# Pacing of the gpsimd queue's indirect row scatters in the first expert layer's routing and expert phases

A Trainium2 kernel in raw Bass, reviewed for correctness before it was run.

## The reference

~~~python
import numpy as np
import jax
import jax.numpy as jnp
def _softmax(x, axis=-1):
    return jax.nn.softmax(x, axis=axis)
def _gelu(x):
    return jax.nn.gelu(x, approximate=True)
def _silu(x):
    return jax.nn.silu(x)
def _sigmoid(x):
    return jax.nn.sigmoid(x)
def _layernorm(x, axis=-1, eps=1e-05):
    m = jnp.mean(x, axis=axis, keepdims=True)
    v = jnp.var(x, axis=axis, keepdims=True)
    return (x - m) / jnp.sqrt(v + eps)
def _scatter_add(tgt, idx, src, axis=0):
    return tgt.at[idx].add(src)
def _segment_sum(src, seg, n):
    return jax.ops.segment_sum(src, seg, n)
kernel_name = 'mk_seq_preln_d2_jaxref_r8_b7c2e4'
def setup_inputs(seed: int=0):
    np.random.seed(seed)
    _w = jnp.asarray
    def _L0_attn_setup():
        import jax, jax.numpy as jnp
        import numpy as np
        B, T = (4, 256)
        D_MODEL = 128
        N_HEADS = 8
        HEAD_DIM = 32
        KV_LRANK = 64
        def _orthogonalize_per_head(w):
            chunks = w.reshape(N_HEADS, HEAD_DIM, D_MODEL)
            def ns(m):
                A = m @ m.T
                Bm = 1.5 * jnp.eye(HEAD_DIM, dtype=m.dtype) - 0.5 * A
                return Bm @ m
            return jax.vmap(ns)(chunks).reshape(w.shape)
        key = jax.random.key(seed)
        ks = jax.random.split(key, 6)
        def lin(k, out_dim, in_dim):
            bound = 1.0 / np.sqrt(in_dim)
            return jax.random.uniform(k, (out_dim, in_dim), jnp.float32, -bound, bound)
        Wq = _orthogonalize_per_head(lin(ks[0], N_HEADS * HEAD_DIM, D_MODEL))
        return {'x': jax.random.normal(ks[1], (B, T, D_MODEL), jnp.float32), 'Wq': Wq, 'Wkv_down': lin(ks[2], KV_LRANK, D_MODEL), 'Wk_up': lin(ks[3], N_HEADS * HEAD_DIM, KV_LRANK), 'Wv_up': lin(ks[4], N_HEADS * HEAD_DIM, KV_LRANK), 'Wo': lin(ks[5], D_MODEL, N_HEADS * HEAD_DIM)}
    _L0_attn_in = _L0_attn_setup()
    def _L0_ffn_setup():
        import jax, jax.numpy as jnp
        import numpy as np
        B, S, D, E, F = (2, 128, 128, 14, 256)
        key = jax.random.key(seed)
        k0, k1, k2, k3 = jax.random.split(key, 4)
        h = jax.random.normal(k0, (B, S, D), jnp.float32)
        gate_w = jax.random.normal(k1, (E, D), jnp.float32) * 0.02
        w1 = jax.random.normal(k2, (E, D, F), jnp.float32) * (1.0 / np.sqrt(D).astype(np.float32))
        b1 = jnp.zeros((E, F), jnp.float32)
        w2 = jax.random.normal(k3, (E, F, D), jnp.float32) * (1.0 / np.sqrt(F).astype(np.float32))
        b2 = jnp.zeros((E, D), jnp.float32)
        return {'h': h, 'gate_w': gate_w, 'w1': w1, 'b1': b1, 'w2': w2, 'b2': b2}
    _L0_ffn_in = _L0_ffn_setup()
    def _L1_attn_setup():
        import jax, jax.numpy as jnp
        import numpy as np
        D_MODEL = 128
        N_HEADS = 16
        HEAD_DIM = D_MODEL // N_HEADS
        EPS = 1e-06
        def _feature_map(t):
            return jax.nn.relu(t) + EPS
        key = jax.random.key(seed)
        ks = jax.random.split(key, 5)
        b, s = (2, 256)
        x = jax.random.normal(ks[0], (b, s, D_MODEL), dtype=jnp.float32)
        scale = 1.0 / np.sqrt(D_MODEL)
        Wq = jax.random.normal(ks[1], (D_MODEL, D_MODEL), dtype=jnp.float32) * scale
        Wk = jax.random.normal(ks[2], (D_MODEL, D_MODEL), dtype=jnp.float32) * scale
        Wv = jax.random.normal(ks[3], (D_MODEL, D_MODEL), dtype=jnp.float32) * scale
        Wo = jax.random.normal(ks[4], (D_MODEL, D_MODEL), dtype=jnp.float32) * scale
        return {'x': x, 'Wq': Wq, 'Wk': Wk, 'Wv': Wv, 'Wo': Wo}
    _L1_attn_in = _L1_attn_setup()
    def _L1_ffn_setup():
        import math
        import jax, jax.numpy as jnp
        import numpy as np
        D_MODEL = 128
        D_FF = 512
        N_EXPERTS = 8
        CAPACITY_FACTOR = 1.25
        L, B = (64, 8)
        def _route(tokens, router_w):
            T = tokens.shape[0]
            E = router_w.shape[0]
            capacity = int(math.ceil(T / E * CAPACITY_FACTOR))
            logits = tokens @ router_w.T
            probs = jax.nn.softmax(logits, axis=-1)
            top1_idx = jnp.argmax(probs, axis=-1)
            top1_prob = jnp.max(probs, axis=-1)
            order = jnp.lexsort((-top1_prob, top1_idx))
            sorted_e = top1_idx[order]
            counts = jnp.bincount(top1_idx, length=E)
            start = jnp.cumsum(counts) - counts
            pos_in_group = jnp.arange(T) - start[sorted_e]
            keep_sorted = pos_in_group < capacity
            keep = jnp.zeros((T,), bool).at[order].set(keep_sorted)
            return jnp.where(keep, top1_idx, 0).astype(jnp.int32)
        key = jax.random.key(seed)
        ks = jax.random.split(key, 6)
        s_in = 1.0 / math.sqrt(D_MODEL)
        s_ff = 1.0 / math.sqrt(D_FF)
        return {'x': jax.random.normal(ks[0], (L, B, D_MODEL), dtype=jnp.float32), 'router_w': jax.random.uniform(ks[1], (N_EXPERTS, D_MODEL), minval=-s_in, maxval=s_in), 'W1': jax.random.uniform(ks[2], (N_EXPERTS, D_MODEL, D_FF), minval=-s_in, maxval=s_in), 'b1': jax.random.uniform(ks[3], (N_EXPERTS, D_FF), minval=-s_in, maxval=s_in), 'W2': jax.random.uniform(ks[4], (N_EXPERTS, D_FF, D_MODEL), minval=-s_ff, maxval=s_ff), 'b2': jax.random.uniform(ks[5], (N_EXPERTS, D_MODEL), minval=-s_ff, maxval=s_ff)}
    _L1_ffn_in = _L1_ffn_setup()
    _d = {'L0_attn_x': _L0_attn_in['x'], 'L0_attn_Wq': _L0_attn_in['Wq'], 'L0_attn_Wkv_down': _L0_attn_in['Wkv_down'], 'L0_attn_Wk_up': _L0_attn_in['Wk_up'], 'L0_attn_Wv_up': _L0_attn_in['Wv_up'], 'L0_attn_Wo': _L0_attn_in['Wo'], 'L0_ffn_gate_w': _L0_ffn_in['gate_w'], 'L0_ffn_w1': _L0_ffn_in['w1'], 'L0_ffn_b1': _L0_ffn_in['b1'], 'L0_ffn_w2': _L0_ffn_in['w2'], 'L0_ffn_b2': _L0_ffn_in['b2'], 'L1_attn_Wq': _L1_attn_in['Wq'], 'L1_attn_Wk': _L1_attn_in['Wk'], 'L1_attn_Wv': _L1_attn_in['Wv'], 'L1_attn_Wo': _L1_attn_in['Wo'], 'L1_ffn_router_w': _L1_ffn_in['router_w'], 'L1_ffn_W1': _L1_ffn_in['W1'], 'L1_ffn_b1': _L1_ffn_in['b1'], 'L1_ffn_W2': _L1_ffn_in['W2'], 'L1_ffn_b2': _L1_ffn_in['b2']}
    _x0 = _d['L0_attn_x']
    _d['L0_attn_x'] = jax.random.normal(jax.random.fold_in(jax.random.key(seed), 1), (8, 1024, 128), dtype=_x0.dtype)
    del _x0
    return _d
def reference(L0_attn_x, L0_attn_Wq, L0_attn_Wkv_down, L0_attn_Wk_up, L0_attn_Wv_up, L0_attn_Wo, L0_ffn_gate_w, L0_ffn_w1, L0_ffn_b1, L0_ffn_w2, L0_ffn_b2, L1_attn_Wq, L1_attn_Wk, L1_attn_Wv, L1_attn_Wo, L1_ffn_router_w, L1_ffn_W1, L1_ffn_b1, L1_ffn_W2, L1_ffn_b2):
    def _L0_attn_ref(x, Wq, Wkv_down, Wk_up, Wv_up, Wo):
        import jax, jax.numpy as jnp
        import numpy as np
        B, T = (4, 256)
        D_MODEL = 128
        N_HEADS = 8
        HEAD_DIM = 32
        KV_LRANK = 64
        def _orthogonalize_per_head(w):
            chunks = w.reshape(N_HEADS, HEAD_DIM, D_MODEL)
            def ns(m):
                A = m @ m.T
                Bm = 1.5 * jnp.eye(HEAD_DIM, dtype=m.dtype) - 0.5 * A
                return Bm @ m
            return jax.vmap(ns)(chunks).reshape(w.shape)
        b, t, _ = x.shape
        q = (x @ Wq.T).reshape(b, t, N_HEADS, HEAD_DIM)
        kv_latent = x @ Wkv_down.T
        k = (kv_latent @ Wk_up.T).reshape(b, t, N_HEADS, HEAD_DIM)
        v = (kv_latent @ Wv_up.T).reshape(b, t, N_HEADS, HEAD_DIM)
        scale = HEAD_DIM ** (-0.5)
        scores = jnp.einsum('bqhd,bkhd->bhqk', q, k) * scale
        attn = jax.nn.softmax(scores, axis=-1)
        out = jnp.einsum('bhqk,bkhd->bqhd', attn, v)
        out = out.reshape(b, t, N_HEADS * HEAD_DIM)
        return out @ Wo.T
    def _L0_ffn_ref(h, gate_w, w1, b1, w2, b2):
        import jax, jax.numpy as jnp
        import numpy as np
        B, S, D, E, F = (2, 128, 128, 14, 256)
        Bb, Ss, Dd = h.shape
        x = h.reshape(Bb * Ss, Dd)
        logits = x @ gate_w.T
        probs = jax.nn.softmax(logits, axis=-1)
        top2_p, top2_i = jax.lax.top_k(probs, 2)
        w = top2_p / jnp.maximum(top2_p.sum(-1, keepdims=True), 1e-10)
        hh = jnp.einsum('nd,edf->nef', x, w1) + b1
        hh = jax.nn.gelu(hh, approximate=False)
        all_out = jnp.einsum('nef,efd->ned', hh, w2) + b2
        n = jnp.arange(x.shape[0])
        out0 = all_out[n, top2_i[:, 0]]
        out1 = all_out[n, top2_i[:, 1]]
        moe_out = w[:, 0:1] * out0 + w[:, 1:2] * out1
        result = jnp.clip(x + moe_out, -100.0, 100.0).reshape(Bb, Ss, Dd)
        return result
    def _L1_attn_ref(x, Wq, Wk, Wv, Wo):
        import jax, jax.numpy as jnp
        import numpy as np
        D_MODEL = 128
        N_HEADS = 16
        HEAD_DIM = D_MODEL // N_HEADS
        EPS = 1e-06
        def _feature_map(t):
            return jax.nn.relu(t) + EPS
        b, s, _ = x.shape
        q = (x @ Wq.T).reshape(b, s, N_HEADS, HEAD_DIM)
        k = (x @ Wk.T).reshape(b, s, N_HEADS, HEAD_DIM)
        v = (x @ Wv.T).reshape(b, s, N_HEADS, HEAD_DIM)
        q = _feature_map(q).transpose(0, 2, 1, 3)
        k = _feature_map(k).transpose(0, 2, 1, 3)
        v = v.transpose(0, 2, 1, 3)
        kv = jnp.einsum('bhsd,bhsm->bhsdm', k, v)
        kv_cum = jnp.cumsum(kv, axis=2)
        out = jnp.einsum('bhsd,bhsdm->bhsm', q, kv_cum)
        k_cum = jnp.cumsum(k, axis=2)
        z = 1.0 / (jnp.einsum('bhsd,bhsd->bhs', q, k_cum) + EPS)
        out = out * z[..., None]
        out = out.transpose(0, 2, 1, 3).reshape(b, s, D_MODEL)
        return out @ Wo.T
    def _L1_ffn_ref(x, router_w, W1, b1, W2, b2):
        import math
        import jax, jax.numpy as jnp
        import numpy as np
        D_MODEL = 128
        D_FF = 512
        N_EXPERTS = 8
        CAPACITY_FACTOR = 1.25
        L, B = (64, 8)
        def _route(tokens, router_w):
            T = tokens.shape[0]
            E = router_w.shape[0]
            capacity = int(math.ceil(T / E * CAPACITY_FACTOR))
            logits = tokens @ router_w.T
            probs = jax.nn.softmax(logits, axis=-1)
            top1_idx = jnp.argmax(probs, axis=-1)
            top1_prob = jnp.max(probs, axis=-1)
            order = jnp.lexsort((-top1_prob, top1_idx))
            sorted_e = top1_idx[order]
            counts = jnp.bincount(top1_idx, length=E)
            start = jnp.cumsum(counts) - counts
            pos_in_group = jnp.arange(T) - start[sorted_e]
            keep_sorted = pos_in_group < capacity
            keep = jnp.zeros((T,), bool).at[order].set(keep_sorted)
            return jnp.where(keep, top1_idx, 0).astype(jnp.int32)
        Lx, Bx, D = x.shape
        T = Lx * Bx
        E = router_w.shape[0]
        tokens = x.reshape(T, D)
        final_e = _route(tokens, router_w)
        out = jnp.zeros_like(tokens)
        for e in range(E):
            h = jax.nn.relu(tokens @ W1[e] + b1[e])
            y = h @ W2[e] + b2[e]
            out = out + jnp.where((final_e == e)[:, None], y, 0.0)
        return out.reshape(Lx, Bx, D)
    x = L0_attn_x
    x = x + _L0_attn_ref(_layernorm(x, axis=-1), L0_attn_Wq, L0_attn_Wkv_down, L0_attn_Wk_up, L0_attn_Wv_up, L0_attn_Wo)
    x = x + _L0_ffn_ref(_layernorm(x, axis=-1), L0_ffn_gate_w, L0_ffn_w1, L0_ffn_b1, L0_ffn_w2, L0_ffn_b2)
    x = x + _L1_attn_ref(_layernorm(x, axis=-1), L1_attn_Wq, L1_attn_Wk, L1_attn_Wv, L1_attn_Wo)
    x = x + _L1_ffn_ref(_layernorm(x, axis=-1), L1_ffn_router_w, L1_ffn_W1, L1_ffn_b1, L1_ffn_W2, L1_ffn_b2)
    return x
_drawn_inputs = setup_inputs
def setup_inputs(seed=0):
    import zlib
    import numpy as np
    out = dict(_drawn_inputs(seed))
    spreads = {'L0_ffn_b1': (0.0, 0.1), 'L0_ffn_b2': (0.0, 0.1)}
    factors = {'L1_ffn_b1': 5.535, 'L1_ffn_b2': 4.466}
    for name, (base, spread) in spreads.items():
        noise = np.random.default_rng([zlib.crc32(name.encode()), seed]).standard_normal(out[name].shape)
        drawn = base * np.exp(spread * noise) if base else spread * noise
        out[name] = jnp.asarray(drawn.astype(out[name].dtype))
    for name, factor in factors.items():
        out[name] = (out[name] * factor).astype(out[name].dtype)
    return out
~~~

## The kernel before

This version passed the check below.

Parts that the change does not touch are left out, as marked.

~~~python
from contextlib import ExitStack
import concourse.bass as bass
from concourse import mybir
F32 = mybir.dt.float32
BF16 = mybir.dt.bfloat16
F16 = mybir.dt.float16
I32 = mybir.dt.int32
U32 = mybir.dt.uint32
ALU = mybir.AluOpType
ACT = mybir.ActivationFunctionType
AX = mybir.AxisListType
P = 128
B, T, D = 8, 1024, 128
NTOK = B * T
TILES = NTOK // P
G = 4
GT = G * P
GROUPS = TILES // G
H0, DH0, LR = 8, 32, 64
HW0 = H0 * DH0
UNITS = B * H0
KT = T // P
HALF = 512
SCALE = float(DH0) ** -0.5
F16_BOUND = 2.0 ** 12
MAX_UNIT = 2.0 ** 14
# ... lines 27 to 30 left out
BT = 256
REGION = NTOK + BT
LN_EPS = 1e-5
FEAT_EPS = 1e-6
# ... lines 35 to 46 left out
def semaphores(ctx, nc, prefix, odd):
# ... lines 48 to 50 left out
    def sem(name):
        held.append(nc.alloc_semaphore(f"{prefix}_{name}", num=next(ids)))
# ... lines 53 to 76 left out
def project(nc, c, X, x_in, w, q2, k2, v0, ESCALE):
    with ExitStack() as ctx:
        def sb(name, shape, dt=F32):
            return ctx.enter_context(nc.sbuf_tensor(name, shape, dt))
# ... lines 81 to 92 left out
        p_xT = ctx.enter_context(nc.psum_tensor("pj_pxT", [P, GT], F32))
        p_lat = ctx.enter_context(nc.psum_tensor("pj_plat", [P, GT], F32))
        p_qk = ctx.enter_context(nc.psum_tensor("pj_pqk", [P, 4, GT], F32))
        p_v = ctx.enter_context(nc.psum_tensor("pj_pv", [P, G, HW0], F32))
# ... lines 97 to 311 left out
SLOTS = 4
TURN = 5
SCORES = 2 * KT
RING = SCORES + 1
SCORE_BANKS = tuple(i % 3 for i in range(SLOTS * SCORES - 4)) + (0, 1, 0, 2)
MAX_BANKS = tuple(i % 3 for i in range(SLOTS * RING))
def last_use(banks, i):
    return next(d for d in range(1, len(banks)) if banks[i - d] == banks[i])
POOL_SUMS = (1, 2, 3, 4)
HALF_SUM = 5
SUMS = len(POOL_SUMS) + 1
def attend(nc, c, q2, k2, v0, o0, inv0, W0, w, ESCALE, wo, wg, oT):
    with ExitStack() as ctx:
        def sb(name, shape, dt=F32):
            return ctx.enter_context(nc.sbuf_tensor(name, shape, dt))
        sem = semaphores(ctx, nc, "at", True)
        KA, KB = 3 * DH0, 3 * DH0 + 2
        Q = T // 4
# ... lines 330 to 340 left out
        p_s = [ctx.enter_context(nc.psum_tensor(f"p_s{i}", [P, HALF], F32)) for i in range(3)]
        p_m = [ctx.enter_context(nc.psum_tensor(f"p_m{i}", [P, HALF], F32)) for i in range(3)]
        p_o = [ctx.enter_context(nc.psum_tensor(f"p_o{i}", [P, 2, Q], F32)) for i in range(2)]
# ... lines 344 to 354 left out
        LOADS, LAST = 5, UNITS // SLOTS - 1
# ... lines 356 to 402 left out
        def _(sp):
# ... lines 404 to 409 left out
            W = row_width(F0)
# ... lines 411 to 676 left out
def block_table(nc, dve, c, count, experts, blocks, tabs, done, n0):
# ... lines 678 to 682 left out
    R = NTOK // BT
# ... lines 684 to 707 left out
SOONER = 5
SURE = (SOONER * T * 2 - E0 * (BT - 1) + BT - 1) // BT
def early_first(nc, dve, c, count, soon, blocks, tabs, temps, MARKS, JUMPS, done, n0):
# ... lines 711 to 715 left out
    R, E = NTOK // BT, E0
# ... lines 717 to 754 left out
TAIL_STEPS = 2
def tables(ctx, nc, name, choices, experts):
# ... lines 757 to 759 left out
    tabs = {n: ctx.enter_context(nc.sbuf_tensor(f"{name}_{n}", [P, w], F32)) for n, w in wide.items()}
    for n, w in (("row", blocks), ("expert", blocks), ("tail", experts)):
        tabs[n] = ctx.enter_context(nc.sbuf_tensor(f"{name}_{n}", [P, w], I32))
    return tabs
def zero_surplus(eng, xs, zeros, experts, surplus, out):
    for n in range(surplus):
        rows = slice(experts * REGION + n * BT, experts * REGION + (n + 1) * BT)
        eng.dma_start(xs[rows, :].rearrange("(p t) d -> p t d", p=P), zeros(n)).then_inc(out, 16)
def zero_tails(eng, xs, zeros, tabs, which, experts, out):
    for e in which:
        row = eng.value_load(tabs["tail"][0:1, e:e + 1], min_val=0, max_val=experts * REGION - BT)
        eng.dma_start(xs[bass.ds(row, BT), :].rearrange("(p t) d -> p t d", p=P), zeros(e)).then_inc(out, 16)
def scatter_rows(pool, xs, SLOT, XN, t, k):
    return pool.indirect_dma_start(xs[:, :], bass.IndirectOffsetOnAxis(ap=SLOT[:, 2 * t + k:2 * t + k + 1], axis=0),
                                   XN[:, t * D:(t + 1) * D], None)
def route2(nc, c, X, XN, GATE, SLOT, MARKS, JUMPS, tabs, o0, xs, wo, wg, oT):
    with ExitStack() as ctx:
        def sb(name, shape, dt=F32):
            return ctx.enter_context(nc.sbuf_tensor(f"r2_{name}", shape, dt))
        sem = semaphores(ctx, nc, "r2", False)
        def ps(name, shape):
            return ctx.enter_context(nc.psum_tensor(f"r2_{name}", shape, F32))
        ST = KT
        oT = oT + [sb(f"oT{i}", [P, 2, GT]) for i in range(2, 4)]
        stats, mv = [sb(f"stats{i}", [P, ST, 6]) for i in range(2)], [sb(f"mv{i}", [P, ST, 2]) for i in range(2)]
        rstd, shift = [sb(f"rstd{i}", [P, ST]) for i in range(2)], [sb(f"shift{i}", [P, ST]) for i in range(2)]
        xT = [sb(f"xT{i}", [P, GT]) for i in range(2)]
        top, totals, sums, prob = sb("top", [P, ST]), sb("totals", [P, TILES]), sb("sums", [P, TILES]), sb("prob", [P, ST, E0])
        best, at = sb("best", [P, ST, 8]), sb("at", [P, ST, 8], U32)
        hot, both, placed = sb("hot", [P, 2, ST, E0]), sb("both", [P, ST, E0]), sb("placed", [P, 2, ST, E0])
        now, start, base = sb("now", [P, E0]), sb("start", [P, E0]), sb("base", [P, E0])
        soon, zeros = sb("soon", [P, E0]), sb("zeros", [P, BT // P, D])
# ... lines 792 to 796 left out
        p_g, p_pos = ps("p_g", [P, 512]), ps("p_pos", [P, 512])
        gate_ps = p_g[:, 0:ST * E0].rearrange("p (t e) -> p t e", e=E0)
        pos_ps = p_pos[:, 0:(ST + 1) * E0].rearrange("p (t e) -> p t e", e=E0)
        (y_d, x_d, stats_d, var_d, root_d, rstd_d, xn_d, pxT_d, xT_d, gate_d, top_d, shift_d, exp_d,
         choice, best_d, hot_d, pos_d, pos_read, base_d, places, slot_d, gates_d, tabs_d, zeros_d, set_d,
# ... lines 802 to 806 left out
        oT_in = [sem(f"oT_in{i}") for i in range(4)]
        rows_out = [sem(f"rows_out{i}") for i in range(2)]
        block = ctx.enter_context(nc.Block())
        def from_first(eng, sem, value):
# ... lines 811 to 815 left out
        def _(sp):
# ... lines 817 to 823 left out
            sp.wait_ge(zeros_d, 1)
            zero_surplus(sp, xs, lambda n: zeros[:, :, :], E0, surplus_of(2, E0), surplus_out)
            sp.wait_ge(tabs_d, 1 + TAIL_STEPS)
            zero_tails(sp, xs, lambda e: zeros[:, :, :], tabs, range(0, E0 // 2), E0, tails_out[0])
            sp.wait_ge(surplus_out, surplus_of(2, E0) * 16)
            sp.wait_ge(tails_out[0], E0 // 2 * 16)
        @block.tensor
        def _(pe):
# ... lines 832 to 854 left out
            def ranks(b):
# ... lines 856 to 858 left out
                from_first(pe, base_d, b)
                nc.tensor.matmul(pos_ps, c["ident"][:, :], base[:, :].unsqueeze(1).broadcast_to([P, ST + 1, E0]),
                                 start=True, stop=False, skip_group_check=True)
                nc.tensor.matmul(pos_ps[:, 0:ST, :], c["stri"][:, :], both[:, :, :], start=False, stop=False, skip_group_check=True)
                for t in range(ST):
                    mm = nc.tensor.matmul(pos_ps[:, t + 1:ST + 1, :], c["ones"][:, :], both[:, t:t + 1, :].broadcast_to([P, ST - t, E0]),
                                          start=False, stop=(t == ST - 1), skip_group_check=True)
                mm.then_inc(pos_d, 1)
            for b in range(2):
# ... lines 868 to 879 left out
        def _(act):
# ... lines 881 to 896 left out
            def keep_bests(b):
                act.wait_ge(choice, 2 * b + 2)
                nc.scalar.copy(GATE[:, b * ST * 2:(b + 1) * ST * 2].rearrange("p (t k) -> p t k", k=2), best[:, :, 0:2]).then_inc(gates_d, 1)
            roots(0)
            for i in range(2):
# ... lines 902 to 911 left out
            act.wait_ge(tabs_d, 1 + TAIL_STEPS)
            zero_tails(act, xs, lambda e: zeros[:, :, :], tabs, range(E0 // 2, E0), E0, tails_out[1])
            act.wait_ge(tails_out[1], (E0 - E0 // 2) * 16)
        @block.vector
        def _(dve):
# ... lines 917 to 928 left out
                if i == 1:
                    dve.wait_ge(stats_d, 2 * n + 2)
                    from_first(dve, xn_d, 2 * b - 2)
                    nc.vector.tensor_scalar(rstd[k][:, :], mv[k][:, :, 1], LN_EPS, None, ALU.add).then_inc(var_d, 1)
            def scales(b):
                k = b % 2
                dve.wait_ge(root_d, b + 1)
                nc.vector.reciprocal(rstd[k][:, :], rstd[k][:, :]).then_inc(rstd_d, 1)
                dve.wait_ge(rstd_d, 2 * b + 1)
                nc.vector.scalar_tensor_tensor(out=shift[k][:, :], in0=mv[k][:, :, 0], scalar=-1.0, in1=rstd[k][:, :],
                                               op0=ALU.mult, op1=ALU.mult).then_inc(rstd_d, 1)
            def shift_logits(b):
                dve.wait_ge(gate_d, 2 * b + 2)
                nc.vector.tensor_reduce(top[:, :], gate_ps, AX.X, ALU.max).then_inc(top_d, 1)
                dve.wait_ge(top_d, b + 1)
                nc.vector.tensor_tensor(prob[:, :, :], gate_ps, top[:, :].unsqueeze(2).broadcast_to([P, ST, E0]),
                                        ALU.subtract).then_inc(shift_d, 1)
            def best_two(b):
                dve.wait_ge(exp_d, b + 1)
                from_first(dve, gates_d, b)
                for t in range(ST):
                    last = nc.vector.max(best[:, t, :], prob[:, t, :])
                last.then_inc(choice, 1)
                nc.vector.tensor_reduce(totals[:, b * ST:(b + 1) * ST], prob[:, :, :], AX.X, ALU.add).then_inc(choice, 1)
            def find_experts(b):
                dve.wait_ge(choice, 2 * b + 1)
                for t in range(ST):
                    last = nc.vector.max_index(at[:, t, :], best[:, t, :], prob[:, t, :])
                last.then_inc(best_d, 1)
            def mark_experts(b):
                dve.wait_ge(best_d, 2 * b + 1)
                for k in range(2):
                    last = nc.vector.scalar_tensor_tensor(out=hot[:, k, :, :], in0=at[:, :, k].unsqueeze(2).broadcast_to([P, ST, E0]), scalar=1.0,
                                                          in1=c["iota"][:, 0:E0].unsqueeze(1).broadcast_to([P, ST, E0]),
                                                          op0=ALU.mult, op1=ALU.is_equal)
                last.then_inc(best_d, 1)
                dve.wait_ge(best_d, 2 * b + 2)
                from_first(dve, pos_d, b)
                nc.vector.tensor_tensor(both[:, :, :], hot[:, 0, :, :], hot[:, 1, :, :], ALU.add).then_inc(hot_d, 1)
            def find_slots(b):
                dve.wait_ge(pos_d, b + 1)
                nc.vector.tensor_tensor(placed[:, :, :, :], hot[:, :, :, :],
                                        pos_ps[:, 0:ST, :].unsqueeze(1).broadcast_to([P, 2, ST, E0]), ALU.mult).then_inc(pos_read, 1)
                nc.vector.tensor_copy(base[:, :], pos_ps[:, ST, :]).then_inc(base_d, 1)
                if b == SOONER - 1:
                    nc.vector.tensor_tensor(soon[:, :], pos_ps[:, ST, :], start[:, :], ALU.subtract).then_inc(soon_d, 1)
                dve.wait_ge(pos_read, b + 1)
                nc.vector.tensor_reduce(tabs["slotf"][:, b * ST * 2:(b + 1) * ST * 2].rearrange("p (t k) -> p k t", k=2), placed[:, :, :, :],
                                        AX.X, ALU.add).then_inc(places, 1)
                dve.wait_ge(places, b + 1)
                nc.vector.tensor_copy(SLOT[:, b * ST * 2:(b + 1) * ST * 2], tabs["slotf"][:, b * ST * 2:(b + 1) * ST * 2]).then_inc(slot_d, 1)
            def gates():
                pairs = GATE[:, :].rearrange("p (t k) -> p t k", k=2)
                dve.wait_ge(gates_d, B)
                dve.wait_ge(choice, 2 * B)
                nc.vector.reciprocal(totals[:, :], totals[:, :]).then_inc(gates_d, 1)
                dve.wait_ge(gates_d, B + 1)
                nc.vector.tensor_tensor(pairs, pairs, totals[:, :].unsqueeze(2).broadcast_to([P, TILES, 2]), ALU.mult).then_inc(gates_d, 1)
                dve.wait_ge(gates_d, B + 2)
                nc.vector.tensor_tensor(sums[:, :], pairs[:, :, 0], pairs[:, :, 1], ALU.add).then_inc(gates_d, 1)
                dve.wait_ge(gates_d, B + 3)
                nc.vector.tensor_scalar(sums[:, :], sums[:, :], 1e-10, None, ALU.max).then_inc(gates_d, 1)
                dve.wait_ge(gates_d, B + 4)
                nc.vector.reciprocal(sums[:, :], sums[:, :]).then_inc(gates_d, 1)
                dve.wait_ge(gates_d, B + 5)
                nc.vector.tensor_tensor(pairs, pairs, sums[:, :].unsqueeze(2).broadcast_to([P, TILES, 2]), ALU.mult)
            nc.vector.tensor_scalar(start[:, :], c["iota"][:, 0:E0], float(REGION), None, ALU.mult).then_inc(set_d, 1)
            nc.vector.tensor_scalar(base[:, :], c["iota"][:, 0:E0], float(REGION), None, ALU.mult).then_inc(set_d, 1)
            nc.vector.memset(zeros[:, :, :], 0.0).then_inc(zeros_d, 1)
            for i in range(2):
                add_attention(0, i)
            scales(0)
            for i in range(2):
                add_attention(1, i)
            for b in range(B):
                shift_logits(b)
                best_two(b)
                if b + 1 < B:
                    scales(b + 1)
                find_experts(b)
                mark_experts(b)
                if b + 2 < B:
                    for i in range(2):
                        add_attention(b + 2, i)
                if b == B - 1:
                    gates()
                find_slots(b)
            dve.wait_ge(set_d, 2)
            dve.wait_ge(base_d, B)
            nc.vector.tensor_tensor(now[:, :], base[:, :], start[:, :], ALU.subtract).then_inc(tabs_d, 1)
            dve.wait_ge(tabs_d, 1)
            dve.wait_ge(soon_d, 1)
            early_first(nc, dve, c, now[:, :], soon[:, :], blocks, tabs, temps, MARKS, JUMPS, tabs_d, 1)
            dve.wait_ge(slot_d, B)
        @block.gpsimd
        def _(pool):
            for b in range(SOONER):
                apart(pool, slot_d, b + 1, passed)
                for t in range(b * ST, (b + 1) * ST):
                    for k in range(2):
                        scatter_rows(pool, xs, SLOT, XN, t, k).then_inc(rows_out[b % 2], 16)
            for i in range(2):
                pool.wait_ge(rows_out[i], len(range(i, SOONER, 2)) * ST * 2 * 16)
def experts(nc, c, name, odd, E, F, act_fn, tabs, blocks, surplus, weights, xs, ys, named, rest=None):
    with ExitStack() as ctx:
        def sb(n, shape, dt=F32):
            return ctx.enter_context(nc.sbuf_tensor(f"{name}_{n}", shape, dt))
        sem = semaphores(ctx, nc, name, odd)
        def ps(n, shape):
            return ctx.enter_context(nc.psum_tensor(f"{name}_{n}", shape, F32))
        AHEAD = 4
        NF, NT = F // P, BT // P
        W = row_width(F)
        wb = [sb(f"w{i}", [P, W + D]) for i in range(AHEAD)]
        w1, b1 = [t[:, 0:F] for t in wb], [t[:, F:F + NF] for t in wb]
        w2 = [t[:, F + NF:W].rearrange("p (f d) -> p f d", f=NF) for t in wb]
        b2 = [t[:, W:W + D] for t in wb]
        xb = [sb(f"xb{i}", [P, NT, D + named * (D + 1)]) for i in range(AHEAD)]
        row_of = [sb(f"row_of{i}", [P, NT], I32) for i in range(AHEAD)]
        y = [sb(f"y{i}", [P, NT, D]) for i in range(AHEAD)]
        xT = [sb(f"xT{i}", [P, BT]) for i in range(2)]
        h = [sb(f"h{i}", [P, NF, BT]) for i in range(2)]
        p_xT = [ps(f"p_xT{i}", [P, 512]) for i in range(2)]
        p_h = [ps(f"p_h{i}", [P, max(NF, 2), BT]) for i in range(2)]
        p_y = [ps(f"p_y{i}", [P, 512]) for i in range(2)]
        rows_in = [sem(f"rows_in{i}") for i in range(AHEAD)]
        y_out = [sem(f"y_out{i}") for i in range(AHEAD)]
        pxT_d, xT_d, ph_d, h_d, py_d, plus_d, y_d, sent, taken, passed = (
            sem(n) for n in ("pxT", "xT", "ph", "h", "py", "plus", "y", "sent", "taken", "passed"))
        late_out, moved_d = [sem(f"late_out{i}") for i in range(2)], sem("moved")
        above = sb("above", [P, 2 * KT, 2 * E0 - 1]) if rest else None
        PH0 = PY0 = 2
        Y0 = SENT0 = AHEAD
        block = ctx.enter_context(nc.Block())
        def turn(pe, j, s, q):
            pe.wait_ge(rows_in[s], (q + 1) * 16)
            for t in range(NT):
                mm = nc.tensor.transpose(p_xT[s % 2][:, t * P:(t + 1) * P], xb[s][:, t, 0:D], c["ident"][:, :])
            mm.then_inc(pxT_d, 1)
        def hidden(pe, j, s, q):
            pe.wait_ge(taken, j + 1)
            pe.wait_ge(xT_d, j + 1)
            for f in range(NF):
                mm = nc.tensor.matmul(p_h[s % 2][:, f, :], w1[s][:, f * P:(f + 1) * P], xT[s % 2][:, :], start=True, stop=True)
            mm.then_inc(ph_d, 1)
        def outputs(pe, j, s, q):
            pe.wait_ge(h_d, j + 1)
            pe.wait_ge(y_d, Y0 + j - 1)
            for t in range(NT):
                for f in range(NF):
                    mm = nc.tensor.matmul(p_y[s % 2][:, t * P:(t + 1) * P], h[s % 2][:, f, t * P:(t + 1) * P], w2[s][:, f, :],
                                          start=(f == 0), stop=(f == NF - 1))
            mm.then_inc(py_d, 1)
        def copy_turned(dve, j, s, q):
            dve.wait_ge(pxT_d, j + 1)
            dve.wait_ge(ph_d, PH0 + j - 1)
            nc.vector.tensor_copy(xT[s % 2][:, :], p_xT[s % 2][:, 0:BT]).then_inc(xT_d, 1)
        def activate(act, j, s, q):
            act.wait_ge(ph_d, PH0 + j + 1)
            act.wait_ge(py_d, PY0 + j - 1)
            for f in range(NF):
                last = nc.scalar.activation(h[s % 2][:, f, :], p_h[s % 2][:, f, :], act_fn, bias=b1[s][:, f:f + 1])
            last.then_inc(h_d, 1)
        def add_bias(dve, j, s, q):
            if named:
                apart(dve, sent, SENT0 + j - AHEAD + 1, passed)
            else:
                apart(dve, y_out[s], 1 + q * 16, passed)
            out_of = p_y[s % 2][:, 0:BT].rearrange("p (t d) -> p t d", t=NT)
            if named:
                dve.wait_ge(rows_in[s], (q + 1) * 16)
                dve.wait_ge(taken, j + 1)
                nc.vector.tensor_copy(row_of[s][:, :], xb[s][:, :, D])
                nc.vector.tensor_tensor(y[s][:, :, :], xb[s][:, :, D + 1:2 * D + 1],
                                        b2[s].unsqueeze(1).broadcast_to([P, NT, D]), ALU.add).then_inc(plus_d, 1)
                apart(dve, py_d, PY0 + j + 1, passed)
                dve.wait_ge(plus_d, j + 1)
                nc.vector.tensor_tensor(y[s][:, :, :], out_of, y[s][:, :, :], ALU.add).then_inc(y_d, 1)
            else:
                dve.wait_ge(py_d, PY0 + j + 1)
                nc.vector.tensor_tensor(y[s][:, :, :], out_of, b2[s].unsqueeze(1).broadcast_to([P, NT, D]), ALU.add).then_inc(y_d, 1)
        def load(sp, j, s, q):
            row = sp.value_load(tabs["row"][0:1, bass.ds(j, 1)], min_val=0, max_val=E * REGION + surplus * BT - BT)
            sp.dma_start(xb[s][:, :, :], xs[bass.ds(row, BT), :].rearrange("(p t) d -> p t d", p=P)).then_inc(rows_in[s], 16)
        def turned(sp, j, s, q):
            apart(sp, pxT_d, j + 1, passed)
        def used(sp, j, s, q):
            apart(sp, y_d, Y0 + j + 1, passed)
        def take(eng, j, s, q):
            e = eng.value_load(tabs["expert"][0:1, bass.ds(j, 1)], min_val=0, max_val=E - 1)
            if not (isinstance(j, int) and j < AHEAD):
                apart(eng, y_d, Y0 + j - AHEAD + 1, passed)
            eng.tensor_copy(wb[s][:, :], weights[:, bass.ds(e, 1), :].rearrange("p o w -> p (o w)")).then_inc(taken, 1)
        def store(eng, j, s, q):
            if named:
                apart(eng, y_d, Y0 + j + 1, passed)
                for t in range(NT):
                    eng.indirect_dma_start(ys[:, :], bass.IndirectOffsetOnAxis(ap=row_of[s][:, t:t + 1], axis=0),
                                           y[s][:, t, :], None, bounds_check=NTOK - 1, oob_is_err=False).then_inc(y_out[s], 16)
            else:
                eng.dma_start(ys[bass.ds(j * BT, BT), :].rearrange("(p t) d -> p t d", p=P), y[s][:, :, :]).then_inc(y_out[s], 16)
        def stored(eng, j, s, q):
            apart(eng, y_out[s], (q + 1) * (16 * NT if named else 16), sent)
        def steps(eng, first, end, *parts):
            def step(r, k):
                for offset, part in parts:
                    m = k + offset
                    part(eng, r * AHEAD + m, m % AHEAD, r + m // AHEAD)
            rounds = (end - first) // AHEAD
            with eng.Fori(0, rounds) as r:
                for k in range(first, first + AHEAD):
                    step(r, k)
            for k in range(first + rounds * AHEAD, end):
                step(0, k)
        @block.sync
        def _(sp):
            for s in range(AHEAD):
                load(sp, s, s, 0)
            if named:
                steps(sp, 0, blocks - AHEAD, (0, used), (AHEAD, load))
            else:
                turned(sp, 0, 0, 0)
                load(sp, AHEAD, 0, 1)
                whole = SURE - AHEAD
                steps(sp, 1, whole, (0, turned), (AHEAD, load), (-1, used), (-1, store))
                for i in range(2):
                    sp.wait_ge(late_out[i], len(range(i, B - SOONER, 2)) * KT * 2 * 16)
                steps(sp, whole, blocks - AHEAD, (0, turned), (AHEAD, load), (-1, used), (-1, store))
                for j in range(blocks - AHEAD - 1, blocks):
                    used(sp, j, j % AHEAD, j // AHEAD)
                    store(sp, j, j % AHEAD, j // AHEAD)
        @block.gpsimd
        def _(pool):
            if named:
                pool.sem_inc(sent, SENT0)
                store(pool, 0, 0, 0)
                store(pool, 1, 1, 0)
                steps(pool, 2, blocks, (0, store), (-2, stored))
                for j in (blocks - 2, blocks - 1):
                    stored(pool, j, j % AHEAD, j // AHEAD)
            else:
                for t in range(SOONER * KT, TILES):
                    for k in range(2):
                        scatter_rows(pool, xs, rest[0], rest[1], t, k).then_inc(late_out[(t // KT - SOONER) % 2], 16)
                for s in range(AHEAD):
                    pool.wait_ge(y_out[s], 1 + len(range(s, blocks, AHEAD)) * 16)
        @block.tensor
        def _(pe):
            pe.sem_inc(py_d, PY0)
            pe.sem_inc(ph_d, PH0)
            turn(pe, 0, 0, 0)
            hidden(pe, 0, 0, 0)
            turn(pe, 1, 1, 0)
            steps(pe, 1, blocks - 1, (0, hidden), (1, turn), (-1, outputs))
            hidden(pe, blocks - 1, (blocks - 1) % AHEAD, (blocks - 1) // AHEAD)
            for j in (blocks - 2, blocks - 1):
                outputs(pe, j, j % AHEAD, j // AHEAD)
        @block.scalar
        def _(act):
            steps(act, 0, blocks, (0, activate))
        @block.vector
        def _(dve):
            dve.sem_inc(y_d, Y0)
            if not named:
                for stores in y_out:
                    dve.sem_inc(stores, 1)
            for j in range(AHEAD):
                take(dve, j, j, 0)
            copy_turned(dve, 0, 0, 0)
            copy_turned(dve, 1, 1, 0)
            def move(b):
                SLOT, XN, MOVED, MARKS, JUMPS = rest
                part, shape = slice(b * 2 * KT, (b + 1) * 2 * KT), [P, 2 * KT, 2 * E0 - 1]
                slotf = tabs["slotf"][:, part]
                nc.vector.tensor_tensor(above[:, :, :], slotf.unsqueeze(2).broadcast_to(shape),
                                        MARKS[:, :].unsqueeze(1).broadcast_to(shape), ALU.is_ge).then_inc(moved_d, 1)
                dve.wait_ge(moved_d, 4 * b + 1)
                nc.vector.tensor_tensor(above[:, :, :], above[:, :, :], JUMPS[:, :].unsqueeze(1).broadcast_to(shape), ALU.mult).then_inc(moved_d, 1)
                dve.wait_ge(moved_d, 4 * b + 2)
                nc.vector.tensor_reduce(tabs["moved"][:, part], above[:, :, :], AX.X, ALU.add).then_inc(moved_d, 1)
                dve.wait_ge(moved_d, 4 * b + 3)
                nc.vector.tensor_tensor(MOVED[:, part], slotf, tabs["moved"][:, part], ALU.add).then_inc(moved_d, 1)
            parts = ((1, copy_turned), (-1, add_bias), (AHEAD - 1, take))
            if rest:
                for b in range(B):
                    steps(dve, 1 + 2 * AHEAD * b, 1 + 2 * AHEAD * (b + 1), *parts)
                    move(b)
            steps(dve, 1 + 2 * AHEAD * B if rest else 1, blocks - AHEAD + 1, *parts)
            for j in range(blocks - AHEAD + 1, blocks + 1):
                if j + 1 < blocks:
                    copy_turned(dve, j + 1, (j + 1) % AHEAD, (j + 1) // AHEAD)
                add_bias(dve, j - 1, (j - 1) % AHEAD, (j - 1) // AHEAD)
def linear(nc, c, X, XN, GATE, SLOT, BESTP, HOT, W1, w, ys):
    with ExitStack() as ctx:
        def sb(name, shape, dt=F32):
            return ctx.enter_context(nc.sbuf_tensor(f"ln_{name}", shape, dt))
        sem = semaphores(ctx, nc, "ln", False)
        def ps(name, shape):
            return ctx.enter_context(nc.psum_tensor(f"ln_{name}", shape, F32))
        wqkv, wo, wr = sb("wqkv", [P, 3 * D]), sb("wo", [P, D]), sb("wr", [P, E1])
        slot = [sb(f"slot{i}", [P, G * 2], I32) for i in range(2)]
        rows = [sb(f"rows{i}", [P, G * 2, D]) for i in range(2)]
        moe = sb("moe", [P, G, D])
        stats, mv, rstd, shift, xn, xT = ({k: sb(f"{n}_{k}", shape) for k in "ac"} for n, shape in (
            ("stats", [P, G, 6]), ("mv", [P, G, 2]), ("rstd", [P, G]), ("shift", [P, G]), ("xn", [P, G, D]), ("xT", [P, GT])))
        qk = [sb(f"qk{i}", [P, 2 * D]) for i in range(2)]
        v1 = [sb(f"v1_{i}", [P, D + 1]) for i in range(2)]
        qT = [sb(f"qT{i}", [P, P]) for i in range(2)]
        kv = [sb(f"kv{i}", [P, KV1 + D]) for i in range(2)]
        raw, state = sb("raw", [P, D + 1]), sb("state", [P, D + H1])
        own_head = sb("own_head", [P, D + H1])
        prod = sb("prod", [P, KV1 + D])
        num, den = sb("num", [P, D]), sb("den", [P, H1])
        o, oT = sb("o", [P, G, D]), sb("oT", [P, GT])
        top, total = sb("top", [P, G]), sb("total", [P, G])
        shifted, prob, rank = (sb(n, [P, G, E1]) for n in ("shifted", "prob", "rank"))
        order, first = sb("order", [P, E1]), sb("first", [P, G])
        eps = sb("eps", [P, 1])
        p_T, p_qkv = ps("p_T", [P, 512]), ps("p_qkv", [P, 512])
        p_cum = ps("p_cum", [P, 3, 512])
        p_prev, p_st, p_y = ps("p_prev", [P, 512]), ps("p_st", [P, 512]), ps("p_y", [P, G, D])
        S = {n: sem(n) for n in (
            "w_in", "ones", "mask", "x_a", "x_c", "stats_a", "stats_c", "root_a", "root_c",
            "rstd_a", "rstd_c", "xn_a", "xn_c", "pxT_a", "pxT_c", "xT_a", "xT_c", "qkv", "qk", "v", "pqT", "qT",
            "kc", "kv", "st", "raw", "state", "cum", "prev", "prod", "o", "poT", "oT", "y", "kept", "logits", "shift",
            "exp", "passed", "w1_in", "moe", "clip", "den", "num", "sum", "eps", "slots", "gated", "top", "router")}
        rows_in = [sem(f"rows_in{i}") for i in range(2)]
        passed = S["passed"]
        block = ctx.enter_context(nc.Block())
        def after(g, n=1):
            return g[0] + (g[1] + n) // 2, (g[1] + n) % 2
        def number(g):
            return g[0] * 2 + g[1]
        def exists(g):
            return not isinstance(number(g), int) or 0 <= number(g) < GROUPS
        def from_first(eng, name, value):
            if not (isinstance(value, int) and value <= 0):
                eng.wait_ge(S[name], value)
        def next_tile(g, t, n=1):
            return after(g, (t + n) // G), (t + n) % G
        def tile_number(g, t):
            return number(g) * G + t
        def prevs(b, tb):
            return b * (KT - 1) + (tb if tb >= 0 else tb + 1)
# ... lines 1273 to 1283 left out
        def _(sp):
            for dst, src in ((wqkv, w["WqkvT"]), (wo, w["Wo1T"]), (wr, w["routerT"])):
                sp.dma_start(dst[:, :], src).then_inc(S["w_in"], 16)
            W = row_width(F1)
# ... lines 1288 to 1537 left out
        def _(dve):
# ... lines 1539 to 1634 left out
            ROUTER = 5
# ... lines 1636 to 1664 left out
BITS = 27
def capacity(nc, c, X, XN, BESTP, HOT, tabs, xs):
    with ExitStack() as ctx:
        def sb(name, shape, dt=F32):
            return ctx.enter_context(nc.sbuf_tensor(f"cp_{name}", shape, dt))
        sem = semaphores(ctx, nc, "cp", True)
        ET = [P, E1, TILES]
# ... lines 1672 to 1674 left out
        SPLIT = P // E1
        PER = NTOK // SPLIT
# ... lines 1677 to 1681 left out
        R = 4
# ... lines 1683 to 1685 left out
        p_count = ctx.enter_context(nc.psum_tensor("cp_p_count", [P, 512], F32))
        p_turned = ctx.enter_context(nc.psum_tensor("cp_p_turned", [P, E1 // 2, P], F32))
        p_rank = ctx.enter_context(nc.psum_tensor("cp_p_rank", [P, E1, TILES], F32))
        p_tiles = ctx.enter_context(nc.psum_tensor("cp_p_tiles", [P, E1, TILES], F32))
# ... lines 1690 to 1693 left out
        tokens_d, sent, masks_d = sem("tokens"), sem("sent"), sem("masks")
        rows_out = [sem(f"rows_out{s}") for s in range(R)]
        SENT0, OWN = R, 6
        block = ctx.enter_context(nc.Block())
# ... lines 1698 to 1772 left out
        def _(sp):
# ... lines 1774 to 1777 left out
            sp.wait_ge(tokens_d, 3)
            zero_surplus(sp, xs, lambda n: zeros[:, E1 + n], E1, surplus_of(1, E1), surplus_out)
            sp.wait_ge(slots_d, 1 + TAIL_STEPS)
            zero_tails(sp, xs, lambda e: zeros[:, e], tabs, range(E1), E1, tails_out)
            sp.wait_ge(surplus_out, surplus_of(1, E1) * 16)
            sp.wait_ge(tails_out, E1 * 16)
# ... lines 1784 to 1800 left out
        def _(pool):
            def scatter(r, s):
                apart(pool, copied, r * R + s + 1, passed)
                for t in range(G):
                    pool.indirect_dma_start(xs[:, :], bass.IndirectOffsetOnAxis(ap=slot[s][:, t:t + 1], axis=0),
                                            xn[s][:, t, :], None).then_inc(rows_out[s], 16)
            def scattered(r, s):
                apart(pool, rows_out[s], (r + 1) * G * 16, sent)
            def within(out, keys, width, last):
                for base, coef, mult in ((0, -SPLIT, 1), (last, SPLIT, -1)):
# ... lines 1811 to 1834 left out
def program(nc, a, out, upto=99):
    with ExitStack() as ctx:
        def sb(n, shape, dt=F32):
            return ctx.enter_context(nc.sbuf_tensor(n, shape, dt))
        def dram(n, shape, dt=F32):
            return nc.dram_tensor(n, shape, dt, kind="Internal").ap()
        c = {n: sb(f"c_{n}", [P, P]) for n in ("ident", "tri", "stri", "ones", "iota")}
        X = sb("X", [P, TILES * D])
        WALL = sb("WALL", [P, max(E0 * (row_width(F0) + D), E1 * (row_width(F1) + D))])
        W0 = WALL[:, 0:E0 * (row_width(F0) + D)].rearrange("p (e w) -> p e w", e=E0)
        W1 = WALL[:, 0:E1 * (row_width(F1) + D)].rearrange("p (e w) -> p e w", e=E1)
        GATE, SLOT = sb("GATE", [P, TILES * 2]), sb("SLOT", [P, TILES * 2], I32)
        MOVED, MARKS, JUMPS = sb("MOVED", [P, TILES * 2], I32), sb("MARKS", [P, 2 * E0 - 1]), sb("JUMPS", [P, 2 * E0 - 1])
        q2, k2 = dram("q2", [2, UNITS, DH0, T], F16), dram("k2", [2, UNITS, DH0, T], F16)
        ESCALE = sb("ESCALE", [P, 1])
# ... lines 1850 to 1855 left out
        BESTP, HOT = sb("BESTP", [P, TILES]), sb("HOT", [P, E1, TILES])
# ... lines 1857 to 1862 left out
        XN = sb("XN", [P, TILES * D])
# ... lines 1864 to 1873 left out
def layout(d):
    import numpy as np
    t = lambda a: np.ascontiguousarray(np.swapaxes(a, -1, -2))
    def expert_rows(w1, b1, w2):
        E = w1.shape[0]
# ... lines 1879 to 1887 left out
def kernel(**inputs):
# ... lines 1889 to 1893 left out
    a = {k: nc.dram_tensor(f"in_{k}", v.shape, mybir.dt.from_np(v.dtype), kind="ExternalInput").ap()
         for k, v in arrays.items()}
    out = nc.dram_tensor("out_0", (B, T, D), F32, kind="ExternalOutput").ap()
# ... lines 1897 to 1900 left out
~~~

## The change

The routed rows of the first expert layer go to DRAM as 128 indirect scatters, 80 in `route2` and 48 late ones in `experts`, all issued from gpsimd, back to back within a batch. The change paces them: from the third scatter of a batch of 16 on, gpsimd waits until all but the latest scatter on that batch's semaphore have landed. This keeps about two scatters in flight, so the descriptor queue stays short while the next scatter is still prepared under the running one. The semaphores, their totals and the final waits stay as they were.

~~~diff
--- before.py
+++ after.py
@@ -1025,8 +1025,11 @@
             for b in range(SOONER):
                 apart(pool, slot_d, b + 1, passed)
                 for t in range(b * ST, (b + 1) * ST):
                     for k in range(2):
+                        n = 2 * (t - b * ST) + k
+                        if n >= 2:
+                            pool.wait_ge(rows_out[b % 2], (b // 2 * ST * 2 + n - 1) * 16)
                         scatter_rows(pool, xs, SLOT, XN, t, k).then_inc(rows_out[b % 2], 16)
             for i in range(2):
                 pool.wait_ge(rows_out[i], len(range(i, SOONER, 2)) * ST * 2 * 16)
 def experts(nc, c, name, odd, E, F, act_fn, tabs, blocks, surplus, weights, xs, ys, named, rest=None):
@@ -1168,9 +1171,12 @@
                     stored(pool, j, j % AHEAD, j // AHEAD)
             else:
                 for t in range(SOONER * KT, TILES):
                     for k in range(2):
-                        scatter_rows(pool, xs, rest[0], rest[1], t, k).then_inc(late_out[(t // KT - SOONER) % 2], 16)
+                        b, n = t // KT - SOONER, 2 * (t % KT) + k
+                        if n >= 2:
+                            pool.wait_ge(late_out[b % 2], (b // 2 * KT * 2 + n - 1) * 16)
+                        scatter_rows(pool, xs, rest[0], rest[1], t, k).then_inc(late_out[b % 2], 16)
                 for s in range(AHEAD):
                     pool.wait_ge(y_out[s], 1 + len(range(s, blocks, AHEAD)) * 16)
         @block.tensor
         def _(pe):
~~~

## The check

The check is the build for the chip, then a run in the instruction-level simulator with its race detector on. The run must end, and the outputs must be finite and agree with the reference within bounds. The ways it can end:

A. it passes
B. a data race: two accesses to the same memory (SBUF, PSUM or DRAM) that nothing orders, a PSUM bank conflict among them
C. a semaphore race: a wait that different increments can meet, or an increment or clear that is not ordered with a wait and can change what the wait sees
D. deadlock or hang: instructions wait on each other for ever, whether the build finds the cycle, the simulator stops, or the run times out
E. NaN or inf turns up in an output or on the way
F. wrong values: finite, but they differ from the reference by more than the check allows
G. a read of memory that was never written or still holds another tile's data, or an access out of bounds
H. the build refuses the kernel: no space, an operand or instruction that the hardware rules do not allow, or a check of the builder such as low-precision accumulation
I. the chip stops the program with an error

## The review, before the run

**Counts.** `ST = KT = 8`, so a batch has 16 scatters and adds 256 to its semaphore.
- `rows_out[0]` serves b = 0, 2, 4 and ends at 768. `rows_out[1]` serves b = 1, 3 and ends at 512. The final waits `len(range(i, SOONER, 2)) * ST * 2 * 16` still match.
- Late part: t = 40..63 gives b = 0..2. `late_out[0]` ends at 512 and `late_out[1]` at 256, as sync expects.
- Largest new wait: b = 4, n = 15 gives (32 + 14) * 16 = 736, with 47 earlier scatters (752) already issued on that semaphore. Every new target is reachable.

**Deadlock.** Each new wait needs only scatters that gpsimd has already issued. The scatters wait on nothing after issue. Sync's `late_out` wait depends on gpsimd, and gpsimd's late loop depends on no other engine. No cycle.

**Data.** Slot indices, source tiles and destinations are unchanged. `apart(pool, slot_d, b + 1, passed)` still orders `SLOT` before its readers. The late scatters read `rest[0]` and `rest[1]`, that is `SLOT` and `XN`, finished in `route2`. `move` writes `MOVED`, not `SLOT`. No shape, dtype, PSUM or numeric change. The new locals `b` and `n` shadow nothing used later.

**What each new wait can be met by.** This is the place of least trust: `pool.wait_ge(rows_out[b % 2], (b // 2 * ST * 2 + n - 1) * 16)`.
- Take b = 0, n = 2. Scatters 0 and 1 are both issued, both with `.then_inc(rows_out[0], 16)`, and nothing waits between them. Gpsimd then waits for 16 while up to 32 can arrive.
- The 16 may be scatter 0's full count, scatter 1's full count, or a mix such as 9 + 7. The value does not say which scatter landed.
- At n = 3 the wait is 32 with 48 possible, and so on. Every new wait is exactly one DMA short of what has been issued on its semaphore.
- The first two scatters of each later same-parity batch are issued without a new wait. At b = 2, n = 2 the target is 272 with 288 issued; batch 0's last scatters were never waited for in full either.
- The late loop repeats the pattern on `late_out`.

Sharing the gpsimd queue does not settle the order. The Trainium skill's DMA page says a transfer's up to 16 engines finish independently, that two in-flight DMAs on one semaphore can fill each other's count, and that each in-flight slot should have its own semaphore. It also says descriptors on one queue start in order but need not finish writing in order.

**How the rest of the kernel does it.** The visible DMA waits take the full amount issued so far on their semaphore. Examples are `rows_in[s]` per slot, `y_out[s]` per slot, `stored` waiting for all `16 * NT`, `scattered` waiting for a slot's whole group, and the totals on `tails_out` and `surplus_out`. The old code also waited on `rows_out` and `late_out` only at their totals. The new waits are the first visible partial waits on a shared DMA semaphore.

**Does it matter that no data hangs on these waits?** No buffer is reused on their strength, so outputs would be right in practice. A race detector that judges semaphores does not need a data hazard: the wait is ambiguous by itself. The first such wait comes at the third scatter of `route2`. It would pass only if the detector treats completions on the gpsimd queue as ordered.

**The repair.** Alternate two semaphores scatter by scatter, so each wait covers all that was issued on its own semaphore. Otherwise, before each scatter wait for the full count issued on its semaphore, and allow one scatter in flight per semaphore.

Chances: A 0.21, B 0.02, C 0.71, D 0.02, E 0.005, F 0.01, G 0.005, H 0.015, I 0.005.

Forecast: C.

## The result

The version failed with a semaphore race.

~~~text
SemaphoreRace: Pool (I-19169) waits for semaphore $134 r2_rows_out0 >= 16, which can be met by Pool (I-19163) (incremented it to 16) and also by Pool (I-19166) (incremented it to 32): on hardware the wait may pass after either.
~~~

## The repair

A later version passed the same check. Against the failing version:

~~~diff
--- before.py
+++ after.py
@@ -1020,24 +1020,23 @@
             dve.wait_ge(soon_d, 1)
             early_first(nc, dve, c, now[:, :], soon[:, :], blocks, tabs, temps, MARKS, JUMPS, tabs_d, 1)
             dve.wait_ge(slot_d, B)
         @block.gpsimd
         def _(pool):
             for b in range(SOONER):
                 apart(pool, slot_d, b + 1, passed)
                 for t in range(b * ST, (b + 1) * ST):
                     for k in range(2):
-                        n = 2 * (t - b * ST) + k
-                        if n >= 2:
-                            pool.wait_ge(rows_out[b % 2], (b // 2 * ST * 2 + n - 1) * 16)
-                        scatter_rows(pool, xs, SLOT, XN, t, k).then_inc(rows_out[b % 2], 16)
-            for i in range(2):
-                pool.wait_ge(rows_out[i], len(range(i, SOONER, 2)) * ST * 2 * 16)
+                        if t:
+                            pool.wait_ge(rows_out[k], t * 16)
+                        scatter_rows(pool, xs, SLOT, XN, t, k).then_inc(rows_out[k], 16)
+            for k in range(2):
+                pool.wait_ge(rows_out[k], SOONER * ST * 16)
 def experts(nc, c, name, odd, E, F, act_fn, tabs, blocks, surplus, weights, xs, ys, named, rest=None):
     with ExitStack() as ctx:
         def sb(n, shape, dt=F32):
             return ctx.enter_context(nc.sbuf_tensor(f"{name}_{n}", shape, dt))
         sem = semaphores(ctx, nc, name, odd)
         def ps(n, shape):
             return ctx.enter_context(nc.psum_tensor(f"{name}_{n}", shape, F32))
         AHEAD = 4
         NF, NT = F // P, BT // P
@@ -1148,40 +1147,39 @@
             for s in range(AHEAD):
                 load(sp, s, s, 0)
             if named:
                 steps(sp, 0, blocks - AHEAD, (0, used), (AHEAD, load))
             else:
                 turned(sp, 0, 0, 0)
                 load(sp, AHEAD, 0, 1)
                 whole = SURE - AHEAD
                 steps(sp, 1, whole, (0, turned), (AHEAD, load), (-1, used), (-1, store))
-                for i in range(2):
-                    sp.wait_ge(late_out[i], len(range(i, B - SOONER, 2)) * KT * 2 * 16)
+                for k in range(2):
+                    sp.wait_ge(late_out[k], (TILES - SOONER * KT) * 16)
                 steps(sp, whole, blocks - AHEAD, (0, turned), (AHEAD, load), (-1, used), (-1, store))
                 for j in range(blocks - AHEAD - 1, blocks):
                     used(sp, j, j % AHEAD, j // AHEAD)
                     store(sp, j, j % AHEAD, j // AHEAD)
         @block.gpsimd
         def _(pool):
             if named:
                 pool.sem_inc(sent, SENT0)
                 store(pool, 0, 0, 0)
                 store(pool, 1, 1, 0)
                 steps(pool, 2, blocks, (0, store), (-2, stored))
                 for j in (blocks - 2, blocks - 1):
                     stored(pool, j, j % AHEAD, j // AHEAD)
             else:
                 for t in range(SOONER * KT, TILES):
                     for k in range(2):
-                        b, n = t // KT - SOONER, 2 * (t % KT) + k
-                        if n >= 2:
-                            pool.wait_ge(late_out[b % 2], (b // 2 * KT * 2 + n - 1) * 16)
-                        scatter_rows(pool, xs, rest[0], rest[1], t, k).then_inc(late_out[b % 2], 16)
+                        if t > SOONER * KT:
+                            pool.wait_ge(late_out[k], (t - SOONER * KT) * 16)
+                        scatter_rows(pool, xs, rest[0], rest[1], t, k).then_inc(late_out[k], 16)
                 for s in range(AHEAD):
                     pool.wait_ge(y_out[s], 1 + len(range(s, blocks, AHEAD)) * 16)
         @block.tensor
         def _(pe):
             pe.sem_inc(py_d, PY0)
             pe.sem_inc(ph_d, PH0)
             turn(pe, 0, 0, 0)
             hidden(pe, 0, 0, 0)
             turn(pe, 1, 1, 0)
~~~

## Which parts matter

Each of these was run through the same check:

- only the part of the repair at lines 1029 to 1034 (from `n = 2 * (t - b * ST) + k`) of the failing version: failed with a semaphore race ("SemaphoreRace: Pool (I-19988) waits for semaphore $196 e0_late_out0 >= 16, which can be met by Pool (I-19982) (incremented it to 16) and also by Pool (I-19985) (incremented it to 32): on hardware the wait may pass after either.")
- only the part of the repair at lines 1157 to 1158 (from `for i in range(2):`) of the failing version: failed with a semaphore race, as before
- only the part of the repair at lines 1175 to 1178 (from `b, n = t // KT - SOONER, 2 * (t % KT) + k`) of the failing version: failed with a semaphore race, as before
- the repair without its part at lines 1029 to 1034 (from `n = 2 * (t - b * ST) + k`) of the failing version: failed with a semaphore race, as before
- the repair without its part at lines 1157 to 1158 (from `for i in range(2):`) of the failing version: deadlocked ("DeadlockException: Deadlock detected! / simulate(): machine quiescent with 9 timeline(s) still parked — deadlock: /   core 0 I-19762: parked on SemWait { wait: SyncWait { sync_type: semaphore, id: 196, ant_name: Some("e0_late_out0"), wait_mode: sem_ge_imm, wait_value: Some(512), wait_reg: None }, receive_overhead_ns: 0 }")
- the repair without its part at lines 1175 to 1178 (from `b, n = t // KT - SOONER, 2 * (t % KT) + k`) of the failing version: failed with a semaphore race ("SemaphoreRace: Pool (I-19988) waits for semaphore $196 e0_late_out0 >= 16, which can be met by Pool (I-19982) (incremented it to 16) and also by Pool (I-19985) (incremented it to 32): on hardware the wait may pass after either.")

## Why

**The fault.** Two scatters in flight share one semaphore, and the wait that follows them asks for less than the sum of what has been issued on it. In `route2` the lines are `pool.wait_ge(rows_out[b % 2], (b // 2 * ST * 2 + n - 1) * 16)` and `.then_inc(rows_out[b % 2], 16)`. The late loop in `experts` has the same shape on `late_out`.

**The arithmetic of the message.** Only one wait asks `rows_out[0]` for 16: b = 0, n = 2, where (0 + 2 - 1) * 16 = 16. By then exactly two scatters have been issued on that semaphore, n = 0 and n = 1, with no wait between them. They can add 32. In the simulated order one took the semaphore to 16 (I-19163) and the other to 32 (I-19166). Since nothing orders their completions, either could supply the 16. The tool says so: "on hardware the wait may pass after either."

Every later new wait has the same defect. The target is always 16 below what has been issued on its semaphore.

**What cures it.** Lines 1029 to 1034 give each `k` its own semaphore: `pool.wait_ge(rows_out[k], t * 16)`. When scatter (t, k) is about to be issued, `rows_out[k]` has had exactly t scatters, so the wait covers all of them and has one meaning. The scatter of the other `k` may still be in flight, so up to two are in flight, and that bound is now guaranteed. This is a cure, not a silenced check. The totals become 40 * 16 = 640 each, in place of 768 and 512.

Lines 1175 to 1178 do the same for the late loop, with `(t - SOONER * KT) * 16`.

**What the runs of parts decide.**
- With only 1029 to 1034, `r2_rows_out0` is no longer reported. The race moves to `e0_late_out0 >= 16`, which is the late loop's b = 0, n = 2.
- The repair without 1175 to 1178 stops at that same late race. The repair without 1029 to 1034 races as before. Both loops therefore had the fault, and both need their part.
- Lines 1157 to 1158 remove no race. They are the accounting that belongs to 1175 to 1178.

**The deadlock without 1157 to 1158.** In sync's program the old wait for `late_out[0]` sits between the two `steps` calls and asks for 2 * 8 * 2 * 16 = 512. In gpsimd's program the repaired late loop raises that semaphore to 24 * 16 = 384, and after it comes the wait on `y_out`. Sync waits for increments that no instruction makes. The message's wait value of 512 on `e0_late_out0` fits only sync's wait; gpsimd's own largest is 23 * 16 = 368.

**Beside the point.** The repair also paces the first two scatters of each later batch, which the failing version issued without a new wait. That follows from counting by `t`, and no run isolates it. Keeping the per-batch semaphores and waiting for the full issued count before each scatter, which leaves at most one scatter in flight per semaphore, should also remove the race; not run.

**Not settled.** No run shows timing, so whether pacing the scatters gains anything is open. The tool stops at its first race, so the later waits of each old loop are condemned by the same arithmetic, not by a message.

## On a chip

The wait really is ambiguous on a chip: the Trainium skill's "DMA: Bandwidth & Descriptors" page says a transfer's engines finish independently, and that two DMAs in flight on one semaphore can fill each other's count. By the code shown the harm would be loose pacing, with more scatters in flight than intended, and not wrong data: no buffer is reused on these waits, and the consumers still stand behind the full totals. No chip run is shown.

## The review in hindsight

The forecast of C was right. The deciding step was to set each new target beside what had already been issued: "Gpsimd then waits for 16 while up to 32 can arrive." It found the first such wait at the third scatter of `route2`, which is the one the tool reported, and said that the late loop repeats the pattern, which the run with only lines 1029 to 1034 confirmed. It also closed the tempting way out, that a wait with no data hazard behind it might be harmless.

There is one real flaw, in the proposed repair. "Alternate two semaphores scatter by scatter" is what the later version does, but the review did not say that the totals must move with it. Sync's `late_out` waits of 512 and 256 have to become 384 each. The repair without that part deadlocked with a wait value of 512.

## What to carry to other kernels

When a change adds a wait in the middle of a stream of DMAs, compare the target with everything already issued on that semaphore. Unless earlier waits have already settled which DMAs make it up, a target below that sum can be met by more than one DMA, even when they come from one queue and no data depends on the wait. To keep N transfers in flight, use N semaphores in rotation and wait on each for its full count before its next transfer. When increments are dealt out differently, recount every total wait on those semaphores, including those on other engines.
